# A change to a kernel

A Trainium2 kernel in Tile. Each change is traced through the code before it is run; then its result is given, and at the end why.

## The inputs

From the reference program:

~~~python
kernel_name = 'mk_prb_d2_jaxref_r8_7fa0b8'
~~~

The reference program's inputs, by name, type and shape:

~~~text
L0_attn_x: float32 [8, 512, 128]
L0_attn_Wk: float32 [128, 128]
L0_attn_Wq: float32 [128, 128]
L0_attn_Wv: float32 [128, 128]
L0_attn_Wo: float32 [128, 128]
L0_attn_bo: float32 [128]
L0_attn_kln_w: float32 [8]
L0_attn_kln_b: float32 [8]
L0_attn_qln_w: float32 [8]
L0_attn_qln_b: float32 [8]
L0_ffn_norm_gamma: float32 [128]
L0_ffn_slot_norm_gamma: float32 [128]
L0_ffn_slot_embeds: float32 [8, 64, 128]
L0_ffn_w1: float32 [8, 128, 512]
L0_ffn_b1: float32 [8, 512]
L0_ffn_w2: float32 [8, 512, 128]
L0_ffn_b2: float32 [8, 128]
L1_attn_w_q12: float32 [128, 256]
L1_attn_w_k12: float32 [128, 256]
L1_attn_w_v: float32 [128, 128]
L1_attn_lambda_q1: float32 [128]
L1_attn_lambda_k1: float32 [128]
L1_attn_lambda_q2: float32 [128]
L1_attn_lambda_k2: float32 [128]
L1_ffn_ln1_weight: float32 [128]
L1_ffn_ln1_bias: float32 [128]
L1_ffn_ln2_weight: float32 [128]
L1_ffn_ln2_bias: float32 [128]
L1_ffn_qkv_weight: float32 [256, 128]
L1_ffn_proj_weight: float32 [128, 128]
L1_ffn_router_weight: float32 [128, 8]
L1_ffn_moe_w1: float32 [8, 128, 512]
L1_ffn_moe_w2: float32 [8, 512, 128]
~~~

## The kernel

This version passes the check below. Parts that the changes do not touch are left out, as marked.

~~~python
import math
from contextlib import ExitStack
import concourse.bass as bass
import concourse.tile as tile
from concourse import mybir
from concourse.masks import make_identity
from concourse._compat import with_exitstack
F32 = mybir.dt.float32
I32 = mybir.dt.int32
U32 = mybir.dt.uint32
AF = mybir.ActivationFunctionType
ALU = mybir.AluOpType
AX = mybir.AxisListType
PSUM = bass.MemoryType.PSUM
DRAM = bass.MemoryType.DRAM
P = 128
EPS = 1e-5
NEG = -1.0e30
BIG = 3.0e38
@with_exitstack
def kernel_body(ctx: ExitStack, tc: tile.TileContext, a: dict, out: bass.AP):
    nc = tc.nc
    NB, T, D = a["L0_attn_x"].shape
    NI = T // P
    NT = NB * NI
    H, S = 16, 8
    G = H // 4
    NE, HID = 8, 512
    NHC = HID // P
    NS = 64
    NM = NE * NS // P
    HB = 4
    CAP = 1280
    NCT = CAP // P
    LAMBDA_INIT = 0.8
    W = D + 4
    FAR = 20000.0
    const = ctx.enter_context(tc.tile_pool(name="const", bufs=1))
    xpool = ctx.enter_context(tc.tile_pool(name="xpool", bufs=1))
    dram = ctx.enter_context(tc.tile_pool(name="dram", bufs=1, space=DRAM))
    small = ctx.enter_context(tc.tile_pool(name="small", bufs=3))
    ps = {}
    def psum_s(name):
        return ps["s"].tile([P, 2, 512], F32, tag="s", name=name)
    def psum_o(name, pool="o"):
        return ps[pool].tile([P, 512], F32, tag="o", name=name)
    def psum_t(name, pool="t"):
        return ps[pool].tile([P, 512], F32, tag="t", name=name)
    x_all = xpool.tile([P, NB, NI, D], F32, name="x_all")
    xn = xpool.tile([P, NB, NI, D], F32, name="xn")
# ... lines 51 to 55 left out
    wka = ffa.enter_context(tc.tile_pool(name="wkfa", bufs=2, side="right"))
    wkb = ffb.enter_context(tc.tile_pool(name="wkfb", bufs=2, side="right"))
    se = wkb.tile([P, NM, D], F32, name="se", bufs=1)
# ... lines 59 to 61 left out
    gcol = const.tile([P, 2], F32, name="gcol")
    for n, key in enumerate(("L0_ffn_norm_gamma", "L0_ffn_slot_norm_gamma")):
        nc.scalar.dma_start(out=gcol[:, n : n + 1], in_=a[key].unsqueeze(1))
    wqkv0 = const.tile([P, 3 * D], F32, name="wqkv0")
# ... lines 66 to 68 left out
    lnrow = const.tile([4, H, S], F32, name="lnrow")
# ... lines 70 to 73 left out
    wo0 = const.tile([P, D], F32, name="wo0")
    nc.sync.dma_start(out=wo0, in_=a["L0_attn_Wo"])
    w1_0 = wkb.tile([P, NE, HID], F32, name="w1_0", bufs=1)
    nc.sync.dma_start(out=w1_0, in_=a["L0_ffn_w1"].rearrange("e d h -> d e h"))
    w2_0 = wkb.tile([P, NE, NHC, D], F32, name="w2_0", bufs=1)
    nc.sync.dma_start(out=w2_0, in_=a["L0_ffn_w2"].rearrange("e (c p) d -> p e c d", p=P))
    b1c = wkb.tile([P, NE, NHC], F32, name="b1c", bufs=1)
    nc.sync.dma_start(out=b1c, in_=a["L0_ffn_b1"].rearrange("e (c p) -> p e c", p=P))
    b2c = wkb.tile([P, NM, D], F32, name="b2c", bufs=1)
# ... lines 83 to 87 left out
    def row_broadcast(ap, n, name):
        t = const.tile([P, n], F32, name=name)
        nc.sync.dma_start(out=t, in_=ap.unsqueeze(0).to_broadcast([P, n]))
        return t
    bo_bc = row_broadcast(a["L0_attn_bo"], D, "bo_bc")
    powers = const.tile([P, 2, NI], F32, name="powers")
    for n, v in enumerate((-0.5, -1.0)):
        nc.gpsimd.memset(powers[:, n], v)
    ident = const.tile([P, P], F32, name="ident")
    make_identity(nc, ident)
    cmask = const.tile([P, 512], F32, name="cmask")
# ... lines 99 to 103 left out
    def rsqrt(out_, in_, eps=EPS):
        if eps:
            nc.gpsimd.tensor_scalar(out=out_, in0=in_, scalar1=eps, scalar2=None, op0=ALU.add)
            in_ = out_
        nc.gpsimd.tensor_tensor(out=out_, in0=in_, in1=powers[:, 0, 0 : in_.shape[1]], op=ALU.pow)
    def newton_guess(y, v):
        nc.vector.tensor_scalar(
            out=y.bitcast(I32), in0=v.bitcast(I32), scalar1=-0.5, scalar2=1597463007.0,
            op0=ALU.mult, op1=ALU.add,
        )
    def transpose4(name, blocks, pool="t"):
        t = psum_t(name, pool)
        for k, blk in enumerate(blocks):
            nc.tensor.transpose(t[:, k * P : (k + 1) * P], blk, ident)
        return t
    xs = dram.tile([NE * CAP, W], F32, name="xs")
    l1p = {}
    def l1_load():
        for name, key, n in (("wv1", "L1_attn_w_v", D), ("wr", "L1_ffn_router_weight", NE)):
            l1p[name] = const.tile([P, n], F32, name=name)
            nc.sync.dma_start(out=l1p[name], in_=a[key])
        wqk = wkb.tile([P, 2, 2 * D], F32, name="wqk", bufs=1)
        for n, key in enumerate(("q12", "k12")):
            nc.sync.dma_start(out=wqk[:, n], in_=a["L1_attn_w_" + key])
        l1p["wqk"] = wqk
        cols = const.tile([P, 4], F32, name="cols")
        for n, key in enumerate(("ln1_weight", "ln1_bias", "ln2_weight", "ln2_bias")):
            nc.sync.dma_start(out=cols[:, n : n + 1], in_=a["L1_ffn_" + key].unsqueeze(1))
        l1p["cols"] = cols
        lam = wkb.tile([P, 4, D], F32, name="lam", bufs=1)
        for n, key in enumerate(("q1", "k1", "q2", "k2")):
            nc.sync.dma_start(
                out=lam[:, n], in_=a["L1_attn_lambda_" + key].unsqueeze(0).to_broadcast([P, D])
            )
        l1p["lam"] = lam
        wnat = wkb.tile([P, 3, D], F32, name="wnat", bufs=1)
        nc.sync.dma_start(out=wnat[:, 0:2], in_=a["L1_ffn_qkv_weight"].rearrange("(c p) d -> p c d", p=P))
        nc.sync.dma_start(out=wnat[:, 2], in_=a["L1_ffn_proj_weight"])
        l1p["wnat"] = wnat
        n = NE * CAP * W // P // 330
        l1p["fill"] = nc.sync.dma_start(
            out=xs.rearrange("(p r) d -> p (r d)", p=P).rearrange("p (n w) -> p n w", n=n),
            in_=cmask[:, 0:330].unsqueeze(1).to_broadcast([P, n, 330]),
        )
    def l1_fold():
        cols, lam, wnat = l1p["cols"], l1p["lam"], l1p["wnat"]
        lprod = lam[:, 0:4:2]
        nc.gpsimd.tensor_tensor(out=lprod, in0=lprod, in1=lam[:, 1:4:2], op=ALU.mult)
        lsum = const.tile([P, 2], F32, name="lsum")
        nc.vector.tensor_reduce(out=lsum, in_=lprod, axis=AX.X, op=ALU.add)
        nc.scalar.activation(lsum, lsum, AF.Exp)
        nlam = const.tile([P, 1], F32, name="nlam")
        nc.vector.tensor_tensor(out=nlam, in0=lsum[:, 1:2], in1=lsum[:, 0:1], op=ALU.subtract)
        nc.vector.tensor_scalar(out=nlam, in0=nlam, scalar1=-LAMBDA_INIT, scalar2=None, op0=ALU.add)
        l1p["nlam"] = nlam
        wqk = l1p["wqk"]
        t = transpose4("wqkT_p", [wqk[:, n, c * D : (c + 1) * D] for c in range(2) for n in range(2)])
        wqkT = wkb.tile([P, NI, D], F32, tag="xn2", name="wqkT", bufs=3)
        nc.scalar.copy(wqkT.rearrange("p k d -> p (k d)"), t)
        pm = psum_t("wm1_p")
        for c in range(2):
            nc.tensor.matmul(
                pm[:, c * D : (c + 1) * D], lhsT=wqkT[:, 2 * c], rhs=wqkT[:, 2 * c + 1], start=True, stop=True
            )
        l1p["wm"] = wm1 = const.tile([P, 2 * D], F32, name="wm1")
        nc.scalar.activation(wm1, pm[:, : 2 * D], AF.Identity, scale=D ** (-0.25))
        t = transpose4("wT_p", [wnat[:, k] for k in range(3)])
        qkvT = wkb.tile([P, 8, 32], F32, name="qkvT", bufs=1)
        nc.scalar.copy(qkvT.rearrange("p v c -> p (v c)"), t[:, : 2 * D])
        projT = const.tile([P, D], F32, name="projT")
# ... lines 174 to 178 left out
        sh = wkb.tile([P, 2, P], F32, name="sh", bufs=1)
        nc.vector.tensor_copy(sh, cols[:, 1:4:2].unsqueeze(2).to_broadcast([P, 2, P]))
        qkv2 = qkvT.rearrange("p v c -> p (v c)")
        pb = psum_t("shift_p")
        nc.tensor.matmul(pb[:, : 2 * D], lhsT=sh[:, 0], rhs=qkv2, start=True, stop=True)
        nc.tensor.matmul(pb[:, 2 * D : 2 * D + NE], lhsT=sh[:, 1], rhs=l1p["wr"], start=True, stop=True)
        bias = const.tile([P, 2 * D + NE], F32, name="bias")
        nc.scalar.copy(bias, pb[:, : 2 * D + NE])
        qkvw = const.tile([P, 2 * D], F32, name="qkvw")
        nc.vector.tensor_scalar(out=qkvw, in0=qkv2, scalar1=cols[:, 0:1], scalar2=None, op0=ALU.mult)
        wrw = const.tile([P, NE], F32, name="wrw")
        nc.vector.tensor_scalar(out=wrw, in0=l1p["wr"], scalar1=cols[:, 2:3], scalar2=None, op0=ALU.mult)
        l1p["projT"], l1p["bias"], l1p["qkvw"], l1p["wrw"] = projT, bias, qkvw, wrw
    def weave(*runs):
        runs = [list(r) for r in runs]
        while runs:
            for r in list(runs):
                if r[0] > 0:
                    r[0] -= 1
                elif next(r[1], "end") == "end":
                    runs.remove(r)
    fp = ExitStack()
    for k, n in (("o", 2), ("t", 6)):
        ps[k] = fp.enter_context(tc.tile_pool(name=f"ps_{k}", bufs=n, space=PSUM))
    ps["s"] = ps["t"]
    def in_order(start, end=None):
        free = mybir.DependencyInfo(mybir.DependencyClass.NoSync, mybir.DependencyReason.DATA)
        last = {}
        for ins in list(nc.cur_bb.bb.instructions)[start:end]:
            if ins.engine in engines:
                if ins.engine in last:
                    tc.add_manual_dep(ins, last[ins.engine], free, reason="order of the trace")
                last[ins.engine] = ins.name
    engines = (nc.tensor.engine, nc.vector.engine, nc.scalar.engine, nc.gpsimd.engine)
    mv_all = xpool.tile([P, NB, NI, 2], F32, name="mv_all")
    rs_all = xpool.tile([P, NB, 2, NI], F32, name="rs_all")
    def ln_rows(b):
        stt = small.tile([P, 4, 6], F32, tag="bn_st", name=f"st_x0_{b}")
        for i in range(NI):
            nc.vector.bn_stats(out=stt[:, i, :], in_=x_all[:, b, i])
            nc.vector.bn_aggr(out=mv_all[:, b, i, :], in_=stt[:, i, :])
    def ln_roots(b):
        rs, var = rs_all[:, b], mv_all[:, b, :, 1]
        nc.vector.tensor_scalar(out=rs[:, 0], in0=var, scalar1=EPS, scalar2=None, op0=ALU.add)
        nc.vector.scalar_tensor_tensor(
            out=rs[:, 1], in0=rs[:, 0], scalar=1e-24 / D, in1=var, op0=ALU.mult, op1=ALU.max
        )
        nc.gpsimd.tensor_tensor(
            out=rs, in0=rs, in1=powers[:, 0].unsqueeze(1).to_broadcast([P, 2, NI]), op=ALU.pow
        )
    def ln_apply0(b, n, out_):
        for i in range(NI):
            nc.vector.tensor_scalar(
                out=out_[:, i], in0=x_all[:, b, i], scalar1=mv_all[:, b, i, 0:1], scalar2=rs_all[:, b, n, i : i + 1],
                op0=ALU.subtract, op1=ALU.mult,
            )
    snT = wka.tile([P, NE * NS], F32, name="snT", bufs=1)
    sn = wkb.tile([P, NM, D], F32, name="sn", bufs=1)
    def slots_norm():
        ss = small.tile([P, 4], F32, tag="ss", name="ss_sn")
        for c in range(NM):
            nc.scalar.activation(sn[:, c], se[:, c], AF.Square, accum_out=ss[:, c : c + 1])
        nc.vector.tensor_scalar(out=ss, in0=ss, scalar1=1e-24, scalar2=1.0 / D, op0=ALU.max, op1=ALU.mult)
        ri = small.tile([P, 4], F32, tag="ri", name="ri_sn")
        rsqrt(ri, ss, 0.0)
        return ri
    def slots_in(ri):
        for c in range(NM):
            nc.vector.tensor_scalar(
                out=sn[:, c], in0=se[:, c], scalar1=ri[:, c : c + 1], scalar2=None, op0=ALU.mult
            )
        nc.vector.tensor_tensor(out=gcol[:, 1:2], in0=gcol[:, 0:1], in1=gcol[:, 1:2], op=ALU.mult)
        t = transpose4("snT_p", [sn[:, c] for c in range(NM)])
        nc.scalar.activation(snT, t, AF.Identity, scale=gcol[:, 1:2])
    ff = {}
    def soft(u, k, lhs, rhs, half):
        if k == 0:
            ff["sm", u] = small.tile([P, 4], F32, tag="sm", name=f"sm_{u}")
        for k in (k, k + 1):
            lg = psum_t(f"lg_{u}_{k}", half)
            nc.tensor.matmul(lg, lhsT=lhs(k), rhs=rhs, start=True, stop=True)
            nm = small.tile([P, 1], F32, tag="nm", name=f"nm_{u}_{k}")
            nc.vector.tensor_reduce(out=nm, in_=lg, axis=AX.X, op=ALU.max, negate=True)
            ff["ex", u, k] = ex = wka.tile([P, T], F32, tag="ex", name=f"ex_{u}_{k}", bufs=7)
            nc.scalar.activation(ex, lg, AF.Exp, bias=nm, accum_out=ff["sm", u][:, k : k + 1])
    def xn2_in(b):
        ff["xn2", b] = xn2 = wkb.tile([P, NI, D], F32, tag="xn2", name=f"xn2_{b}", bufs=3)
        ln_apply0(b, 1, xn2)
    def dispatch(b):
        u = f"d{b}"
        def start():
            t = transpose4(f"xn2T_p{b}", [ff["xn2", b][:, i] for i in range(NI)])
            ff["xn2T", b] = xn2T = wka.tile([P, T], F32, tag="xn2T", name=f"xn2T_{b}", bufs=NB)
            nc.scalar.copy(xn2T, t)
        def logits(k):
            soft(u, k, lambda c: snT[:, c * P : (c + 1) * P], ff["xn2T", b], "s")
        def scale(k):
            rd = small.tile([P, 2], F32, tag="rd", name=f"rd_{b}_{k}")
            nc.vector.reciprocal(rd, ff["sm", u][:, k : k + 2])
            for c in (k, k + 1):
                ex = ff["ex", u, c]
                nc.vector.tensor_scalar(
                    out=ex, in0=ex, scalar1=rd[:, c - k : c - k + 1], scalar2=None, op0=ALU.mult
                )
        def turn(k):
            if k == 0:
                ff["disp"] = wkb.tile([P, NI, NE * NS], F32, tag="disp", name=f"disp_{b}", bufs=1)
            for c in (k, k + 1):
                t = transpose4(f"dt_{b}_{c}", [ff["ex", u, c][:, i * P : (i + 1) * P] for i in range(NI)])
                nc.scalar.copy(ff["disp"][:, :, c * P : (c + 1) * P], t.rearrange("p (i m) -> p i m", i=NI))
        def end():
            r0 = b // HB
            if b % HB == 0:
                ff["slT", r0] = wkb.tile([P, NE, HB, NS], F32, tag="slT", name=f"slT_{r0}")
# ... lines 293 to 302 left out
    def combine(b, pool="s"):
        u = f"c{b}"
        def logits(k):
            xn2T = ff["xn2T", b]
            soft(u, k, lambda i: xn2T[:, i * P : (i + 1) * P], snT, pool)
        def turn(k):
            if k == 0:
                ff["comb", b] = wka.tile([P, NM, T], F32, tag="comb", name=f"comb_{b}")
                ff["rc", b] = rc = small.tile([P, NI], F32, tag="rc", name=f"rc_{b}")
                nc.vector.reciprocal(rc, ff["sm", u])
            for i in (k, k + 1):
                t = transpose4(f"ct_{b}_{i}", [ff["ex", u, i][:, c * P : (c + 1) * P] for c in range(NM)])
                (nc.vector.tensor_copy if i % 2 else nc.scalar.copy)(
                    ff["comb", b][:, :, i * P : (i + 1) * P], t.rearrange("p (c n) -> p c n", c=NM)
                )
        def end():
            pf = psum_o(f"pf_{b}") if pool == "s" else psum_t(f"pf_{b}")
            for i in range(NI):
                for c in range(NM):
# ... lines 322 to 331 left out
    def jobs(todo):
# ... lines 333 to 335 left out
        def rows_of(b):
            if b is not None and ("xn2", b) not in ff:
                xn2_in(b)
        def begin(b):
            if b is not None and b not in made:
                rows_of(b)
                made[b] = dispatch(b)
                made[b][0]()
        def after_(b):
            n = ds.index(b) + 1 if b in ds else len(ds)
            return ds[n] if n < len(ds) else None
        if todo[0][0] is dispatch:
            begin(ds[0])
        for kind, b in todo + [(None, None)]:
            new = made[b] if kind is dispatch else kind(b) if kind else None
            nxt = None
            if kind is dispatch:
                nxt = after_(b)
            elif kind and ds and b is not None:
                nxt = next((d for d in ds if d not in made), None)
            if new:
                new[1](0)
# ... lines 358 to 378 left out
    def slot_ffn(r0):
        slT = ff["slT", r0]
        ff["eo", r0] = eo = wka.tile([P, NM, HB, D], F32, tag="eo", name=f"eo_{r0}")
        def up(e):
            hT = wkb.tile([P, NHC, HB * NS], F32, tag="hT", name=f"hT_{r0}_{e}", bufs=4)
            for hp in range(NHC // 2):
                ph = psum_t(f"ph_{r0}_{e}_{hp}", "s")
                for k in range(2):
                    hc = 2 * hp + k
# ... lines 388 to 391 left out
                for k in range(2):
                    hc = 2 * hp + k
                    nc.scalar.activation(
                        hT[:, hc, :], ph[:, k * 256 : (k + 1) * 256], AF.Gelu, bias=b1c[:, e, hc : hc + 1]
                    )
            ff["hT", e] = hT
# ... lines 398 to 421 left out
    def chain(*gens):
        for g in gens:
            yield from g
    def pause(n):
        for _ in range(n):
            yield
    def rest_in():
        for b in range(3, NB):
            ln_rows(b)
            yield
            ln_roots(b)
            yield
    def late_in(bs):
        for b in bs:
            ln_apply0(b, 0, xn[:, b])
            yield
            nc.gpsimd.tensor_tensor(
                out=x_all[:, b], in0=x_all[:, b], in1=bo_bc.unsqueeze(1).to_broadcast([P, NI, D]), op=ALU.add
            )
            yield
    first = len(nc.cur_bb.bb.instructions)
    warm = psum_o("warm")
    for _ in range(5):
# ... lines 445 to 460 left out
    def attention_in():
        wm = const.tile([P, 2 * H], F32, name="wm")
# ... lines 463 to 468 left out
        rows = const.tile([P, H], F32, name="rows")
# ... lines 470 to 477 left out
        jrow = const.tile([P, 4], F32, name="jrow")
        nc.vector.tensor_reduce(out=jrow, in_=rows.rearrange("p (r j) -> p j r", r=4), axis=AX.X, op=ALU.add)
        jone = const.tile([P, 4], F32, name="jone")
# ... lines 481 to 483 left out
        lnc = const.tile([P, 4], F32, name="lnc")
        t = psum_t("lnc_p")
        nc.tensor.transpose(t[:, 0:4], lnrow.rearrange("n h s -> n (h s)"), ident[0:4, 0:4])
        nc.vector.tensor_copy(lnc, t[:, 0:4])
# ... lines 488 to 490 left out
        kw = const.tile([P, 4], F32, name="kw")
        nc.vector.tensor_scalar(out=kw, in0=jrow, scalar1=lnc[:, 2:3], scalar2=None, op0=ALU.mult)
        kb = const.tile([P, 4], F32, name="kb")
# ... lines 494 to 498 left out
    for _ in jobs([(combine, 0), (dispatch, 6), (combine, 1), (dispatch, 7)]):
# ... lines 500 to 503 left out
    sput = const.tile([P, 2, NT], U32, name="sput")
    place = const.tile([P, NT], F32, name="place")
    tri = const.tile([P, P], F32, name="tri")
    ones = const.tile([P, P], F32, name="ones")
    rev = const.tile([P, NI, NE], F32, name="rev")
    seen = const.tile([P, NT + 1, NE], F32, name="seen")
# ... lines 510 to 527 left out
        def __getattr__(self, op):
            def run(*args, **kw):
                n = max(math.prod(v.shape[1:]) for v in (*args, *kw.values()) if isinstance(v, bass.AP))
                room[0] -= 0.1 + 0.001 * n
                return getattr(nc.vector, op)(*args, **kw)
            return run
# ... lines 534 to 536 left out
        def __getattr__(self, op):
            def run(out_, in_, *args, **kw):
                spare[0] -= 0.17 + 0.0008 * math.prod(out_.shape[1:])
                return getattr(nc.scalar, op)(out_, in_, *args, **kw)
            return run
    act = Beside()
    def ln_stats(name, rows):
        stt = small.tile([P, 4, 6], F32, tag="bn_st", name=f"st_{name}")
        mv = small.tile([P, 4, 2], F32, tag="bn_mv", name=f"mv_{name}")
# ... lines 546 to 550 left out
        rs = small.tile([P, 4], F32, tag="bn_rs", name=f"rs_{name}")
        rsqrt(rs, mv[:, :, 1])
        nmr = small.tile([P, 4], F32, tag="nmr", name=f"nmr_{name}")
# ... lines 554 to 557 left out
    def ln_apply(outs, rows, rs, nmr):
        for k, (o, r) in enumerate(zip(outs, rows)):
            act.activation(o, r, AF.Identity, bias=nmr[:, k : k + 1], scale=rs[:, k : k + 1])
            yield 1, "act"
    passed = set()
    PRODS, BEHIND = 4, 1
    def after(what, s_):
        while s_ >= 0 and (what, s_) not in passed:
            yield 1, ""
    def lead(s_):
        wk, qkv = lw["wk"], lw["qkv"]
        n = s_ + 1
        def wt(tag, shape, **kw):
            return wk.tile([P] + shape, F32, tag=f"l_{tag}", name=f"l_{tag}_{s_}", **kw)
# ... lines 572 to 575 left out
        r2 = small.tile([P, 4], F32, tag="r2", name=f"r2_{s_}")
# ... lines 577 to 583 left out
        for ip in range(NI // 2):
            pq = psum_t(f"pqkv_{s_}_{ip}")
            for k in range(2):
                i = 2 * ip + k
                nc.tensor.matmul(
                    pq[:, k * 256 : (k + 1) * 256], lhsT=xnT[:, s_, i * P : (i + 1) * P], rhs=l1p["qkvw"],
                    start=True, stop=True,
                )
            for k in range(2):
                i = 2 * ip + k
                dve.scalar_tensor_tensor(
                    out=qkv[:, s_, i].rearrange("p v c s -> p (v c s)"), in0=pq[:, k * 256 : (k + 1) * 256],
                    scalar=r2[:, i : i + 1], in1=l1p["bias"][:, : 2 * D], op0=ALU.mult, op1=ALU.add,
                )
            if ip == 0:
                yield 1, "pe"
        yield 3, "pool"
        yield from after("sc", s_ - 2)
        sc = wt("sc", [NI * H, NB], bufs=2)
        q = qkv[:, s_, :, :, 0:2].rearrange("p i v r s -> p (i v) r s")
        def of(t, c):
            return qkv[:, t, :, :, c].rearrange("p i v s -> p (i v) s").unsqueeze(2).to_broadcast([P, NI * H2, 2, S])
        def prod(kind, t):
            return wt("prod", [NI * H2, 2, S], bufs=PRODS)
        def sum_q(t, pr):
            dve.tensor_reduce(
                out=sc[:, :, t], in_=pr.rearrange("p x r s -> p (x r) s"), axis=AX.X, op=ALU.add
            )
        behind = []
# ... lines 613 to 625 left out
        mx = wt("mx", [NI * H])
        dve.tensor_reduce(out=mx, in_=sc[:, :, :n], axis=AX.X, op=ALU.max)
        yield 1, "dve"
        dve.tensor_tensor(
            out=sc[:, :, :n], in0=sc[:, :, :n], in1=mx.unsqueeze(2).to_broadcast([P, NI * H, n]), op=ALU.subtract
        )
        yield 1, ""
        act.activation(sc[:, :, :n], sc[:, :, :n], AF.Exp)
        yield 3, "dve"
        dve.tensor_reduce(out=mx, in_=sc[:, :, :n], axis=AX.X, op=ALU.add)
        dve.reciprocal(mx, mx)
        yield from after("at1", s_ - 1)
# ... lines 638 to 641 left out
        for t in range(n):
            pr = prod("v", t) if t else at4
            nc.gpsimd.tensor_tensor(
                out=pr, in0=of(t, 3),
                in1=sc[:, :, t].rearrange("p (x r) -> p x r", r=2).unsqueeze(3).to_broadcast([P, NI * H2, 2, S]),
                op=ALU.mult,
            )
# ... lines 649 to 656 left out
        for pr in behind:
            dve.tensor_tensor(out=at4, in0=at4, in1=pr, op=ALU.add)
            yield 1, "dve"
        passed.add(("sc", s_))
        at3 = at1.rearrange("p i (h c) -> p (i h) c", c=S)
        dve.tensor_tensor(
# ... lines 663 to 671 left out
        yield 4, "pe"
        pp = psum_t(f"pp_{s_}")
        for i in range(NI):
            nc.tensor.matmul(
                pp[:, i * D : (i + 1) * D], lhsT=a1T[:, i * P : (i + 1) * P], rhs=l1p["projT"], start=True, stop=True
            )
        ha = wt("ha", [NI, D])
# ... lines 679 to 692 left out
        def rtile(name, shape=(NI, NE)):
            return small.tile([P] + list(shape), F32, tag=f"r_{name}", name=f"r_{name}_{s_}", bufs=1)
        def over_e(t):
            return t.unsqueeze(2).to_broadcast([P, NI, NE])
        yield from after("route", s_ - 1)
        pl = psum_t(f"pl_{s_}")
        for i in range(NI):
            nc.tensor.matmul(
                pl[:, i * NE : (i + 1) * NE], lhsT=zT[:, i * P : (i + 1) * P], rhs=l1p["wrw"], start=True, stop=True
            )
        lg = rtile("lg")
        dve.tensor_tensor(
            out=lg, in0=pl[:, : NI * NE].rearrange("p (i e) -> p i e", i=NI),
            in1=l1p["bias"][:, 2 * D :].unsqueeze(1).to_broadcast([P, NI, NE]), op=ALU.add,
        )
        pool = nc.gpsimd
# ... lines 709 to 725 left out
        dve.tensor_reduce(out=most[:, 1], in_=lg, axis=AX.X, op=ALU.max)
        ex = rtile("ex", (NI,))
        act.activation(ex, most[:, 1], AF.Exp)
        yield 1, "pool"
        pool.tensor_tensor(out=off, in0=lg, in1=over_e(most[:, 1]), op=ALU.subtract)
# ... lines 731 to 743 left out
        ns = slice(s_ * NI, (s_ + 1) * NI)
        pr = psum_t(f"prank_{s_}")[:, : NI * NE]
        rank = pr.rearrange("p (i e) -> p i e", i=NI)
        nc.tensor.matmul(pr, lhsT=ones, rhs=seen[:, ns].rearrange("p i e -> p (i e)"), start=True, stop=False)
# ... lines 748 to 752 left out
        at_ = rtile("at", (2, NI))
        dve.tensor_reduce(out=at_, in_=tmp, axis=AX.X, op=ALU.add)
        yield 1, "pool"
        w0 = rtile("w0", (NI,))
        pool.tensor_scalar(out=w0, in0=ex, scalar1=1.0, scalar2=None, op0=ALU.add)
        pool.tensor_tensor(out=w0, in0=w0, in1=powers[:, 1], op=ALU.pow)
        pool.tensor_tensor(out=z2[:, :, D], in0=ex, in1=w0, op=ALU.mult)
        pool.tensor_tensor(out=z2[:, :, D + 1], in0=w0, in1=z2[:, :, D], op=ALU.subtract)
        act.copy(z2[:, :, D + 2], place[:, ns])
# ... lines 762 to 772 left out
        for i in range(NI):
            m = s_ * NI + i
            for k in range(2):
# ... lines 776 to 781 left out
                tc.add_manual_dep(put.ins, l1p["fill"].ins.name, sync, reason="zeros come first")
# ... lines 783 to 786 left out
    with ExitStack() as at:
        pads = at.enter_context(tc.tile_pool(name="pads", bufs=1, reuse_waits="tile"))
        wkp = at.enter_context(tc.tile_pool(name="wkp", bufs=1, reuse_waits="tile"))
        PW = S + 1
        def v_of(t):
            return t[:, :, PW:].rearrange("p i (h z w) -> p i h z w", z=2, w=PW)[:, :, :, 0]
        vpads, mcols = [], []
        for n in range(3):
            t = pads.tile([P, NI, PW * (2 * H + 1)], F32, name=f"vpad{n}")
# ... lines 796 to 798 left out
        for n in range(4):
            t = pads.tile([P, NI, P], F32, name=f"mcol{n}")
# ... lines 801 to 803 left out
        NG = NI * 2 * H
        ORDER = (0, 2, 1, 3)
        st = {}
        def newton_step(name, eng, y, v):
            z = small.tile(list(y.shape), F32, tag="nw_z", name=f"nwz_{name}", bufs=2)
            eng.tensor_tensor(out=z, in0=y, in1=y, op=ALU.mult)
            eng.tensor_tensor(out=z, in0=z, in1=v, op=ALU.mult)
            eng.tensor_scalar(out=z, in0=z, scalar1=-0.5, scalar2=1.5, op0=ALU.mult, op1=ALU.add)
            eng.tensor_tensor(out=y, in0=y, in1=z, op=ALU.mult)
        def prep_xT(b):
            t = transpose4(f"xnT_{b}", [xn[:, b, i] for i in range(NI)])
            st["xnT", b] = wkp.tile([P, T], F32, tag="xnT", name=f"xnT_{b}")
            act.copy(st["xnT", b], t)
            st["qk", b] = wkp.tile([P, NI, 2 * H, S], F32, tag="qk", name=f"qk_{b}")
        def prep_qkv(b, i):
            pq = psum_t(f"pq_{b}_{i}")
            nc.tensor.matmul(
                pq[:, : 3 * D], lhsT=st["xnT", b][:, i * P : (i + 1) * P], rhs=wqkv0, start=True, stop=True
# ... lines 822 to 824 left out
            if i == 0:
                st["sq", b] = wkp.tile([P, NG, S], F32, tag="sq", name=f"sq_{b}")
# ... lines 827 to 833 left out
        def prep_var(b):
            s2 = small.tile([P, NG], F32, tag="s2", name=f"s2_{b}", bufs=2)
            dve.tensor_reduce(out=s2, in_=st["sq", b], axis=AX.X, op=ALU.add)
            nc.vector.tensor_scalar(out=s2, in0=s2, scalar1=1.0 / S, scalar2=EPS, op0=ALU.mult, op1=ALU.add)
            y = small.tile([P, NG], F32, tag="nw_y", name=f"nwy_{b}", bufs=2)
            newton_guess(y, s2)
            st["s2", b], st["rs", b] = s2, y
        def prep_rs(b, k):
            newton_step(f"{b}_{k}", nc.gpsimd if b else nc.vector, st["rs", b], st["s2", b])
        def prep_norm(b, n):
            rs = st["rs", b].rearrange("p (i h) -> p i h", i=NI)[:, :, n * H : (n + 1) * H]
            qk = st["qk", b][:, :, n * H : (n + 1) * H, :]
            (nc.gpsimd if b else nc.vector).tensor_tensor(
                out=qk, in0=qk, in1=rs.unsqueeze(3).to_broadcast([P, NI, H, S]), op=ALU.mult
            )
        def prep_T(b, n):
            qk = st["qk", b]
            t = transpose4(
                f"{'qk'[n]}T_p{b}", [qk[:, i, n * H : (n + 1) * H].rearrange("p h s -> p (h s)") for i in range(NI)]
            )
            if n == 0:
                st["qT", b] = wkp.tile([P, T], F32, tag="qT", name=f"qT_{b}", bufs=2)
                act.activation(st["qT", b], t, AF.Identity, bias=lnc[:, 1:2], scale=lnc[:, 0:1])
            else:
                st["kTp", b] = t
        def prep_k(b, j):
            k = wkp.tile([P, T], F32, tag="kj", name=f"kj_{b}_{j}", bufs=9)
            act.activation(k, st["kTp", b], AF.Identity, bias=kb[:, j : j + 1], scale=kw[:, j : j + 1])
            st["k", b, j] = k
        PREP = {
# ... lines 864 to 880 left out
        MSUB = ((3,), (2,), (1, 0))
        ESUB = ((0,), (1,), (2, 3))
        def m_head(g, k, r):
            b, j = g // G, ORDER[g % G]
            rr = slice(32 * r, 32 * r + 32)
            sc = psum_t(f"sm_{g}_{k}_{r}")
            o = 0
            for i in MSUB[k]:
                w = (i + 1) * P
                nc.tensor.matmul(
                    sc[:, o : o + w], lhsT=st["qT", b][rr, i * P : (i + 1) * P], rhs=st["k", b, j][rr, :w],
                    start=True, stop=True,
                )
# ... lines 894 to 896 left out
            for i in MSUB[k]:
                w = (i + 1) * P
                junk = wk.tile([P, T], F32, tag="junk", name=f"junk_{g}_{i}_{r}", bufs=1)
                nc.vector.tensor_tensor_reduce(
                    out=junk[:, :w], in0=sc[:, o : o + w], in1=cmask[:, 512 - w : 512],
                    scale=-1.0, scalar=BIG, op0=ALU.add, op1=ALU.min,
                    accum_out=mcols[2 * (b % 2) + (g % G) // 2][:, i, col : col + 1],
                )
                o += w
        def q2_make(b, half):
            t = transpose4(f"mT_{b}_{half}", [mcols[2 * (b % 2) + half][:, i] for i in range(NI)])
            q2 = wk.tile([P, T], F32, tag="q2", name=f"q2_{b}_{half}", bufs=3)
            dve.tensor_tensor(out=q2, in0=t, in1=st["qT", b], op=ALU.add)
            st["q2", b, half] = q2
        def e_head(g, k, r):
            b, j = g // G, ORDER[g % G]
            rr = slice(32 * r, 32 * r + 32)
            if r == 0:
                st["pt", g, k] = wke.tile([P, 4, T], F32, tag="pt", name=f"pt_{g}_{k}", bufs=3)
            sc = psum_t(f"se_{g}_{k}_{r}")
            o = 0
            for c in ESUB[k]:
                w = T - c * P
                nc.tensor.matmul(
                    sc[:, o : o + w], lhsT=st["k", b, j][rr, c * P : (c + 1) * P],
                    rhs=st["q2", b, (g % G) // 2][rr, c * P : T], start=True, stop=True,
                )
                o += w
            nc.scalar.activation(st["pt", g, k][:, r, :o], sc[:, :o], AF.Exp)
        def e_mask(g, k):
            pt = st["pt", g, k].rearrange("p r (z w) -> p r z w", z=2)
            n = len(ESUB[k])
            nc.gpsimd.affine_select(
                out=pt[:, :, :n, :P], in_=pt[:, :, :n, :P], pattern=[[0, 4], [0, n], [1, P]],
                compare_op=ALU.is_ge, fill=0.0, base=0, channel_multiplier=-1,
            )
        def av(g, k):
# ... lines 934 to 938 left out
            for c in ESUB[k]:
                w = T - c * P
                for r in range(4):
                    at_ = (2 * (4 * r + j) + 1 - second) * PW
                    nc.tensor.matmul(
                        po[32 * r : 32 * r + 2 * PW, c * P : T], lhsT=vpads[b % 3][:, c, at_ : at_ + 2 * PW],
                        rhs=pt[:, r, o : o + w], start=(c == 0 and not second), stop=(c == NI - 1 and second == 1),
                    )
                o += w
        def out_copy(h):
            osb = wke.tile([P, T], F32, tag="osb", name=f"osb_{h}", bufs=1)
            act.copy(osb, st["po", h])
            st["osb", h] = osb
        def out_att(h):
            b, j = h // 2, ORDER[2 * (h % 2)]
            if h % 2 == 0:
                st["att", b] = wke.tile([P, NI, D], F32, tag="att", name=f"att_{b}")
# ... lines 956 to 958 left out
            rec = small.tile([P, 4 * NI, 2], F32, tag="rec", name=f"rec_{h}")
# ... lines 960 to 964 left out
        def out_T(b):
            t = transpose4(f"attT_{b}", [st["att", b][:, i] for i in range(NI)])
            st["attT", b] = wke.tile([P, T], F32, tag="attT", name=f"attT_{b}", bufs=1)
            act.copy(st["attT", b], t)
        def out_x(b):
            pw = psum_t(f"pw_{b}")
            for i in range(NI):
                nc.tensor.matmul(
                    pw[:, i * D : (i + 1) * D], lhsT=st["attT", b][:, i * P : (i + 1) * P], rhs=wo0,
                    start=True, stop=True,
                )
            dve.tensor_tensor(
                out=x_all[:, b], in0=pw.rearrange("p (i d) -> p i d", i=NI), in1=x_all[:, b], op=ALU.add
            )
        AHEAD = 9
        N3 = 3 * NB * G
        fp.close()
        ps["t"] = at.enter_context(tc.tile_pool(name="ps_t0", bufs=7, space=PSUM))
        ps["o"] = at.enter_context(tc.tile_pool(name="ps_o0", bufs=1, space=PSUM))
        wk = at.enter_context(tc.tile_pool(name="wk0", bufs=2, reuse_waits="tile"))
        po_all = psum_o("po")
        nc.vector.memset(po_all, 0.0)
        def last_combine(b):
            return combine(b, "t")
        rest = jobs([(last_combine, b) for b in range(4, NB)])
        pieces = [lambda piece=piece: piece(0) for piece in PREP.values()]
        for what in "pcppppcpcpppcpcpccppppp":
            if what == "c":
                next(rest)
            else:
                pieces.pop(0)()
        routing_in()
        leads = []
        ROOM = 0.8
        SPARE, CAPA = 0.5, 1.0
        def step_leads(slot_, pe_free, pool_free, more, at_once=()):
            room[0] = min(room[0] + more, more)
            spare[0] = min(spare[0] + more * SPARE, CAPA * more)
            for r in sorted(leads, key=lambda r: bool(at_once) and r[2] == "put"):
                if slot_ < r[1] or (r[2] == "pe" and not pe_free) or (r[2] in ("pool", "put") and not pool_free):
                    continue
                if r[2] in ("dve", "row", "sum") and room[0] <= 0 or r[2] == "act" and spare[0] <= 0:
                    continue
                if r[2] in ("pool", "put"):
                    pool_free = False
                nxt = next(r[0], None)
                while nxt and nxt[0] == 1 and nxt[1] in at_once:
                    nxt = next(r[0], None)
                if nxt is None:
                    leads.remove(r)
                else:
                    r[1], r[2] = slot_ + nxt[0], nxt[1]
        for e_ in range(-AHEAD, N3 + 4):
            m_ = e_ + AHEAD
            if e_ == 0:
                for _ in rest:
                    pass
                ffa.close()
                lw["wk"] = l1.enter_context(tc.tile_pool(name="wkl", bufs=1, side="right", reuse_waits="tile"))
                lw["qkv"] = lw["wk"].tile([P, NB, NI, H2, 4, S], F32, name="l_qkv")
                wke = at.enter_context(tc.tile_pool(name="wke0", bufs=2, reuse_waits="tile"))
            ge, ke = e_ // 3, e_ % 3
            gm, km = m_ // 3, m_ % 3
            if e_ < 0:
                for n in range(4):
                    m_head(gm, km, n)
            for n in range(4):
                if 0 <= e_ < N3:
                    e_head(ge, ke, n)
                    if m_ < N3:
                        m_head(gm, km, (n + 2) % 4)
                piece = PREP.get((m_ % (3 * G), n))
                if gm // G + 1 < NB and piece is not None:
                    piece(gm // G + 1)
                if n == 1:
                    if m_ >= 7 and (m_ - 7) % 6 == 0 and m_ - 7 < N3:
                        u = (m_ - 7) // 6
                        q2_make(u // 2, u % 2)
                    if ge > 0 and ge % G == 0 and ke == 2:
                        out_T(ge // G - 1)
                    if ge >= G and ge % G == 1 and ke == 0:
                        out_x(ge // G - 1)
                        leads.append([lead(ge // G - 1), 4 * e_ + 4, ""])
                if n == 3:
                    if ke == 1 and ge % 2 == 0 and 0 < ge <= NB * G:
                        out_att(ge // 2 - 1)
                if e_ < 0:
                    next(rest, None)
                step_leads(4 * e_ + n, n == 1, n < 3, ROOM)
            if 0 <= e_ < N3:
                e_mask(ge, ke)
            if 0 <= e_ - 1 < N3:
                av((e_ - 1) // 3, (e_ - 1) % 3)
                if (e_ - 1) % 6 == 5:
                    out_copy((e_ - 1) // 6)
        in_order(first)
    with ExitStack() as l1b:
        df = ExitStack()
        for k, n in (("d", 3), ("o", 2), ("t", 3)):
            ps[k] = df.enter_context(tc.tile_pool(name=f"ps_{k}1", bufs=n, space=PSUM, reuse_waits="tile"))
        wpool = l1b.enter_context(tc.tile_pool(name="wpool", bufs=1, reuse_waits="tile"))
        w1_1 = wpool.tile([P, NE, HID], F32, name="w1_1")
        nc.sync.dma_start(out=w1_1, in_=a["L1_ffn_moe_w1"].rearrange("e d h -> d e h"))
        w2_1 = wpool.tile([P, NE, NHC, D], F32, name="w2_1")
        nc.sync.dma_start(out=w2_1, in_=a["L1_ffn_moe_w2"].rearrange("e (c p) d -> p e c d", p=P))
        cols = l1p["cols"]
        OUT = (1.0 - LAMBDA_INIT) * math.sqrt(D)
        dd = {}
        LATE = tuple(range(NB - 1, NB))
        wka = lw["wka"] = l1b.enter_context(tc.tile_pool(name="wka", bufs=2, reuse_waits="tile"))
        def diff_qk(b):
            for c in range(2):
                pq = psum_t(f"pqk_{b}_{c}")
                nc.tensor.matmul(
                    pq, lhsT=l1p["wm"][:, c * D : (c + 1) * D], rhs=xnT[:, b], start=True, stop=True
                )
                dd["qk", b, c] = o = wka.tile([P, T], F32, tag=f"qk1_{c}", name=f"qk1_{b}_{c}")
                nc.scalar.copy(o, pq)
                yield
        def diff_v(b):
            pv = psum_t(f"pv1_{b}")
            for i in range(NI):
                nc.tensor.matmul(
                    pv[:, i * D : (i + 1) * D], lhsT=xnT[:, b, i * P : (i + 1) * P], rhs=l1p["wv1"], start=True, stop=True
                )
            dd["v", b] = v = wka.tile([P, NI, D], F32, tag="v1", name=f"v1_{b}")
            nc.scalar.copy(v.rearrange("p i d -> p (i d)"), pv)
        def diff_scores(b, i):
            u = f"{b}_{i}"
            nm = small.tile([P, 2], F32, tag="nm", name=f"nm1_{u}")
            dd["ex", b, i] = ex = wka.tile([P, 2, T], F32, tag="ex1", name=f"ex1_{u}", bufs=4)
            if i == 0:
                dd["sm", b] = small.tile([P, NI, 2], F32, tag="sm1", name=f"sm1_{b}")
            sm = dd["sm", b][:, i]
            for k in range(2):
                sc = psum_t(f"s1_{u}_{k}", "d" if b not in LATE else "t")
                nc.tensor.matmul(
                    sc, lhsT=dd["qk", b, k][:, i * P : (i + 1) * P], rhs=xnT[:, b], start=True, stop=True
                )
                nc.vector.tensor_reduce(out=nm[:, k : k + 1], in_=sc, axis=AX.X, op=ALU.max, negate=True)
                nc.scalar.activation(ex[:, k, :], sc, AF.Exp, bias=nm[:, k : k + 1], accum_out=sm[:, k : k + 1])
                yield
        def diff_both(b, i):
            u = f"{b}_{i}"
            ex, sm = dd["ex", b, i], dd["sm", b][:, i]
            cc = small.tile([P, 1], F32, tag="cc", name=f"cc1_{u}")
            nc.vector.reciprocal(cc, sm[:, 1:2])
            nc.vector.scalar_tensor_tensor(
                out=cc, in0=sm[:, 0:1], scalar=l1p["nlam"], in1=cc, op0=ALU.mult, op1=ALU.mult
            )
            nc.vector.scalar_tensor_tensor(
                out=ex[:, 0, :], in0=ex[:, 1, :], scalar=cc, in1=ex[:, 0, :], op0=ALU.mult, op1=ALU.add
            )
        def diff_T(b, i):
            ex = dd["ex", b, i]
            t = transpose4(f"dT_p{b}_{i}", [ex[:, 0, c * P : (c + 1) * P] for c in range(NI)])
            dd["dT", b, i] = dT = wka.tile([P, T], F32, tag="dT", name=f"dT_{b}_{i}", bufs=3)
            nc.scalar.copy(dT, t)
        def diff_out(b, i):
            if i == 0:
                dd["po", b] = wka.tile([P, T], F32, tag="po1", name=f"po1_{b}") if b in LATE else psum_o(f"po1_{b}")
                dd["ss", b] = small.tile([P, NI], F32, tag="ss1", name=f"ss1_{b}")
            dT, ss = dd["dT", b, i], dd["ss", b]
            to = dd["po", b][:, i * D : (i + 1) * D]
            po = psum_t(f"po1_{b}_{i}")[:, :D] if b in LATE else to
            for c in range(NI):
                nc.tensor.matmul(
                    po, lhsT=dT[:, c * P : (c + 1) * P], rhs=dd["v", b][:, c], start=(c == 0), stop=(c == NI - 1),
                )
            if b in LATE:
                nc.vector.tensor_copy(to, po)
            junk = wka.tile([P, D], F32, tag="sqj1", name=f"sqj1_{b}_{i}")
            nc.scalar.activation(junk, po, AF.Square, scale=1.0 / OUT, accum_out=ss[:, i : i + 1])
            if i == NI - 1:
                dd["ri", b] = ri = small.tile([P, NI], F32, tag="ri1", name=f"ri1_{b}")
                sm0 = dd["sm", b][:, :, 0]
                nc.gpsimd.tensor_scalar(out=ri, in0=sm0, scalar1=D * EPS / OUT**2, scalar2=None, op0=ALU.mult)
                nc.gpsimd.tensor_tensor(out=ri, in0=ri, in1=sm0, op=ALU.mult)
                nc.gpsimd.tensor_tensor(out=ri, in0=ri, in1=ss, op=ALU.add)
                rsqrt(ri, ri, 0.0)
        def diff_end(b):
            po, ri = dd["po", b], dd["ri", b]
            for i in range(NI):
                if b in LATE:
                    nc.vector.tensor_scalar(
                        out=po[:, i * D : (i + 1) * D], in0=po[:, i * D : (i + 1) * D], scalar1=ri[:, i : i + 1],
                        scalar2=None, op0=ALU.mult,
                    )
                    continue
                nc.vector.scalar_tensor_tensor(
                    out=x_all[:, b, i], in0=po[:, i * D : (i + 1) * D], scalar=ri[:, i : i + 1],
                    in1=x_all[:, b, i], op0=ALU.mult, op1=ALU.add,
                )
            if b not in LATE:
                store(b)
        def diff(bs):
            us = [(b, i) for b in bs for i in range(NI)]
            yield from diff_qk(bs[0])
# ... lines 1163 to 1167 left out
            yield from diff_scores(*us[2])
            more = diff_qk(bs[1]) if len(bs) > 1 else iter(())
            for m, (b, i) in enumerate(us):
                diff_T(b, i)
                if m + 1 < len(us):
                    diff_both(*us[m + 1])
                if i == 1 and b - 1 in bs:
                    diff_end(b - 1)
                yield
# ... lines 1177 to 1180 left out
                yield
                if i == 1 and b + 1 in bs:
                    diff_v(b + 1)
                    yield
                if i == 2 and b + 2 in bs:
                    more = diff_qk(b + 2)
                for _ in range((1, 0, 1, 2)[i] if m else 4):
                    if next(more, "end") != "end":
                        yield
# ... lines 1190 to 1194 left out
        def store(b):
            bases.append(
                nc.sync.dma_start(out=out[b].rearrange("(i p) d -> p i d", p=P), in_=x_all[:, b]).ins.name
            )
        slot_ = 4 * (N3 + 4)
        tail = len(nc.cur_bb.bb.instructions)
        run = diff(range(LATE[0]))
        going = True
        while going or leads:
            going = next(run, "end") != "end"
            for _ in range(1):
                step_leads(slot_, True, True, 9.0, ('none',))
                slot_ += 1
        for b in LATE:
            store(b)
        l1.close()
        df.close()
        for k, n in (("s", 2), ("o", 2), ("t", 2)):
            ps[k] = l1b.enter_context(tc.tile_pool(name=f"ps_{k}2", bufs=n, space=PSUM, reuse_waits="tile"))
        wk = l1b.enter_context(tc.tile_pool(name="wkm", bufs=2))
        backs = [[]]
        ee = {}
        def rows_get(e):
            xe = wk.tile([P, NCT, W], F32, tag="xe", name=f"xe_{e}", bufs=3)
            rows = xs[e * CAP : (e + 1) * CAP].rearrange("(c p) d -> p c d", p=P)
            for c0, c1 in ((0, 4), (4, NCT)) if e == 0 else ((0, NCT),):
                get = nc.sync.dma_start(out=xe[:, c0:c1], in_=rows[:, c0:c1])
                for name in puts:
                    tc.add_manual_dep(get.ins, name, sync, reason="any token may be in this expert's slots")
            ee["xe", e] = xe
        def rows_in(e):
            xe = ee["xe", e]
            first = small.tile([P, NCT], F32, tag="first", name=f"first_{e}", bufs=2)
            nc.vector.tensor_scalar(
                out=first, in0=xe[:, :, D + 3], scalar1=float((NE - e) * CAP), scalar2=None, op0=ALU.is_equal
            )
            wt_ = small.tile([P, NCT], F32, tag="wt", name=f"wt_{e}", bufs=2)
            nc.vector.tensor_tensor(out=wt_, in0=first, in1=xe[:, :, D + 1], op=ALU.mult)
            nc.vector.tensor_tensor(out=wt_, in0=wt_, in1=xe[:, :, D], op=ALU.add)
            to = small.tile([P, NCT], U32, tag="to", name=f"to_{e}", bufs=4)
            nc.vector.tensor_scalar(out=to, in0=xe[:, :, D + 2], scalar1=FAR, scalar2=None, op0=ALU.add)
            ee["wt", e], ee["to", e] = wt_, to
        def expert_T(e, c0, n):
            w = n * P
            t = transpose4(f"xeT_p{e}_{c0}", [ee["xe", e][:, c0 + k, :D] for k in range(n)])
            ee["xeT", e, c0] = xeT = wk.tile([P, T], F32, tag="xeT", name=f"xeT_{e}_{c0}")
            nc.vector.tensor_scalar(
                out=xeT[:, :w], in0=t[:, :w], scalar1=cols[:, 2:3], scalar2=cols[:, 3:4], op0=ALU.mult, op1=ALU.add
            )
        def expert_up(e, c0, n, hp):
            w, xeT = n * P, ee["xeT", e, c0]
            if hp == 0:
                ee["hT", e, c0] = wk.tile([P, NHC, T], F32, tag="hTm", name=f"hTm_{e}_{c0}")
            ph = psum_s(f"phm_{e}_{c0}_{hp}")
            for k in range(2):
                hc = 2 * hp + k
                nc.tensor.matmul(
                    ph[:, k, :w], lhsT=w1_1[:, e, hc * P : (hc + 1) * P], rhs=xeT[:, :w], start=True, stop=True
                )
            nc.scalar.activation(ee["hT", e, c0][:, 2 * hp : 2 * hp + 2, :w], ph[:, :, :w], AF.Gelu)
        def expert_down(e, c0, n, ks):
            hT = ee["hT", e, c0]
            if c0 == 0 and ks[0] == 0:
                ee["es", e] = wk.tile([P, NCT, D], F32, tag="es", name=f"es_{e}", bufs=4)
# ... lines 1259 to 1270 left out
            for k in range(n):
# ... lines 1272 to 1276 left out
                back = nc.gpsimd.indirect_dma_start(
                    out=out_rows, out_offset=bass.IndirectOffsetOnAxis(ap=ee["to", e][:, c : c + 1], axis=0),
                    in_=es[:, c], in_offset=None, bounds_check=NB * T - 1, oob_is_err=False,
                    compute_op=ALU.add,
# ... lines 1281 to 1283 left out
                for name in backs[e] if e else bases:
                    tc.add_manual_dep(back.ins, name, sync, reason="a row is read and written by each addition")
                backs[e + 1].append(back.ins.name)
        late = diff(LATE)
        def late_steps(n):
            for _ in range(n):
                next(late, None)
        def late_add(e):
# ... lines 1292 to 1294 left out
            for b in LATE:
                add = nc.gpsimd.dma_start(
                    out=out[b].rearrange("(i p) d -> p i d", p=P),
                    in_=dd["po", b].rearrange("p (i d) -> p i d", i=NI), accum_op=ALU.add,
                )
                for name in backs[e + 1]:
                    tc.add_manual_dep(add.ins, name, sync, reason="a row is read and written by each addition")
                new.append(add.ins.name)
            backs[e + 1] = new
        BLOCKS = [(e, c0, min(4, NCT - c0)) for e in range(NE) for c0 in range(0, NCT, 4)]
        AFTER = 6
# ... lines 1306 to 1313 left out
        for m, (e, c0, n) in enumerate(BLOCKS):
            if c0 == 0 and e + 2 < NE:
                rows_get(e + 2)
            half = range(n // 2), range(n // 2, n)
            if m == 0:
                expert_down(e, c0, n, range(n))
            for hp in range(2):
                if m + 1 < len(BLOCKS):
                    expert_up(*BLOCKS[m + 1], hp)
                if hp == 1 and m + 2 < len(BLOCKS):
                    if BLOCKS[m + 2][1] == 0:
                        rows_in(BLOCKS[m + 2][0])
                    expert_T(*BLOCKS[m + 2])
                if m > 0:
                    expert_down(e, c0, n, half[hp])
                late_steps(((1,0)[hp]) if m >= 3 else 0)
            if e == AFTER and c0 + n == NCT:
                late_add(e)
        in_order(tail)
_INS = [
# ... lines 1334 to 1340 left out
_OUTS = [((8, 512, 128), "float32")]
def kernel(**inputs):
# ... lines 1343 to 1349 left out
    for name in _INS:
        v = _np.ascontiguousarray(inputs[name])
        arrays[f"in_{name}_dram"] = v
        aps[name] = nc.dram_tensor(
# ... lines 1354 to 1356 left out
    for i, (shape, dtype) in enumerate(_OUTS):
        dt = _mybir.dt.from_np(_np.dtype(dtype))
        outs.append(nc.dram_tensor(f"out_{i}_dram", shape, dt, kind="ExternalOutput").ap())
# ... lines 1360 to 1364 left out
~~~

## The check

Each version is built for the chip and then run in the instruction-level simulator with its race detector on. The run must end, and the outputs must be finite and agree with the reference within bounds. A version can fail by a data race, a semaphore race, a deadlock, NaN or inf, wrong values, a read of memory that it has not written, or a refusal by the build. The simulator fills memory that was never written with NaN and refuses most reads of bytes that still belong to an earlier tile. Tile gives a tile its slot at its first write; tiles of one tag take their slots in the order in which the code first writes them, while other ready work may be reordered; a deadlock over slots is found when the kernel is built.

## Change 1, to the kernel above

~~~diff
--- before.py
+++ after.py
@@ -1060,7 +1060,7 @@
         in_order(first)
     with ExitStack() as l1b:
         df = ExitStack()
-        for k, n in (("d", 3), ("o", 2), ("t", 3)):
+        for k, n in (("o", 2), ("t", 6)):
             ps[k] = df.enter_context(tc.tile_pool(name=f"ps_{k}1", bufs=n, space=PSUM, reuse_waits="tile"))
         wpool = l1b.enter_context(tc.tile_pool(name="wpool", bufs=1, reuse_waits="tile"))
         w1_1 = wpool.tile([P, NE, HID], F32, name="w1_1")
@@ -1092,32 +1092,36 @@
         def diff_scores(b, i):
             u = f"{b}_{i}"
             nm = small.tile([P, 2], F32, tag="nm", name=f"nm1_{u}")
-            dd["ex", b, i] = ex = wka.tile([P, 2, T], F32, tag="ex1", name=f"ex1_{u}", bufs=4)
+            dd["ex", b, i] = ex = wka.tile([P, T], F32, tag="ex1", name=f"ex1_{u}", bufs=4)
             if i == 0:
                 dd["sm", b] = small.tile([P, NI, 2], F32, tag="sm1", name=f"sm1_{b}")
             sm = dd["sm", b][:, i]
             for k in range(2):
-                sc = psum_t(f"s1_{u}_{k}", "d" if b not in LATE else "t")
+                sc = psum_t(f"s1_{u}_{k}")
                 nc.tensor.matmul(
                     sc, lhsT=dd["qk", b, k][:, i * P : (i + 1) * P], rhs=xnT[:, b], start=True, stop=True
                 )
                 nc.vector.tensor_reduce(out=nm[:, k : k + 1], in_=sc, axis=AX.X, op=ALU.max, negate=True)
-                nc.scalar.activation(ex[:, k, :], sc, AF.Exp, bias=nm[:, k : k + 1], accum_out=sm[:, k : k + 1])
+                if k == 0:
+                    dd["ex0", b, i] = sc
+                nc.scalar.activation(
+                    sc if k == 0 else ex, sc, AF.Exp, bias=nm[:, k : k + 1], accum_out=sm[:, k : k + 1]
+                )
                 yield
         def diff_both(b, i):
             u = f"{b}_{i}"
             ex, sm = dd["ex", b, i], dd["sm", b][:, i]
             cc = small.tile([P, 1], F32, tag="cc", name=f"cc1_{u}")
             nc.vector.reciprocal(cc, sm[:, 1:2])
+            nc.vector.tensor_scalar(
+                out=cc, in0=cc, scalar1=sm[:, 0:1], scalar2=l1p["nlam"], op0=ALU.mult, op1=ALU.mult
+            )
             nc.vector.scalar_tensor_tensor(
-                out=cc, in0=sm[:, 0:1], scalar=l1p["nlam"], in1=cc, op0=ALU.mult, op1=ALU.mult
-            )
-            nc.vector.scalar_tensor_tensor(
-                out=ex[:, 0, :], in0=ex[:, 1, :], scalar=cc, in1=ex[:, 0, :], op0=ALU.mult, op1=ALU.add
+                out=ex, in0=ex, scalar=cc, in1=dd["ex0", b, i], op0=ALU.mult, op1=ALU.add
             )
         def diff_T(b, i):
             ex = dd["ex", b, i]
-            t = transpose4(f"dT_p{b}_{i}", [ex[:, 0, c * P : (c + 1) * P] for c in range(NI)])
+            t = transpose4(f"dT_p{b}_{i}", [ex[:, c * P : (c + 1) * P] for c in range(NI)])
             dd["dT", b, i] = dT = wka.tile([P, T], F32, tag="dT", name=f"dT_{b}_{i}", bufs=3)
             nc.scalar.copy(dT, t)
         def diff_out(b, i):
~~~

### Trace

1. The hunks.
   - Pool hunk: `("d", 3), ("o", 2), ("t", 3)` becomes `("o", 2), ("t", 6)`. Tag "t" of `ps_t1` goes from 3 to 6 one-bank slots, and `ps["d"]` is no longer made.
   - `ex` hunk: the tile shrinks from `[P, 2, T]` to `[P, T]`, still tag `ex1` with 4 bufs.
   - `sc` hunk: `psum_t(f"s1_{u}_{k}")` takes pool "t" for every b.
   - Exp hunk: for k == 0 the output is `sc` itself, in PSUM, remembered as `dd["ex0", b, i]`. For k == 1 it is `ex`.
   - `diff_both` hunk: `cc` comes from a `tensor_scalar` with two pointer scalars, and the sum reads `ex` and the PSUM tile.
   - `diff_T` hunk: the slices lose an index.

2. PSUM space. Before, 3 + 2 + 3 = 8 banks; after, 2 + 6 = 8. A [P, 512] F32 tile is 2048 bytes, one bank. This fits the 8 banks. The only printed use of "d" was in `diff_scores`, and that line is replaced. Closed as far as printed lines show.

3. Is the new Exp legal? ScalarE reads `sc` and writes it in place, fp32, at the same addresses. The Trainium skill's PSUM page allows ScalarE to read PSUM and write 4-byte dtypes there. `accum_out` is an SBUF column and `bias` an SBUF column. `tensor_reduce` on VectorE reads the raw scores before this, ordered through `nm`, so the maximum is not taken from exponentials. Legal.

4. Is the new `scalar_tensor_tensor` legal? `in0=ex` is in SBUF and `in1=dd["ex0", b, i]` in PSUM, so one tensor input comes from PSUM; the skill's limit is one. The output is SBUF. In `tensor_scalar`, `sm[:, 0:1]` and `l1p["nlam"]` are both F32 [P, 1], and the skill requires only that two pointer scalars share a dtype.

5. Arithmetic. Before: ex0 + ex1 · (s0 · nlam / s1). Now `cc` = (1/s1) · s0 · nlam, and `ex` = ex1 · cc + ex0. The factors are the same. `diff_T` reads `ex[:, c * P : (c + 1) * P]`, the sum. The values agree.

6. What has changed in lifetimes? Before, each `sc` died at its own Exp. Now the k = 0 tile holds a "t" slot until `diff_both(b, i)` reads it. The question is whether "t" always has enough slots, and in which pool.

7. First run, `run = diff(range(LATE[0]))`, so b = 0..6, with `ps_t1` of 6 slots. The loop at trip m does `diff_T(us[m])`, then `diff_both(us[m+1])`. The visible prologue reaches `diff_scores(*us[2])` before trip m = 0, so ex0 of us[1] and us[2] are both open there: 2 slots held, 4 left for k = 1 scores, `transpose4`, `pqk`, `pv1` and the leads' `pq`, `pp`, `pl`, `prank`. Lines 1163 to 1167 and 1177 to 1180 are left out, so the exact middle trips are not formed. At about two or three held out of 6, no shortage is shown. Middle trips, for example us[5] = (1, 1), look the same.

8. Second run, `late = diff(LATE)`, b = 7 only. `LATE = tuple(range(NB - 1, NB))` = (7,). Before it is stepped, `df.close()` ends `ps_t1`, and
   `for k, n in (("s", 2), ("o", 2), ("t", 2)):` rebinds `ps["t"]` to `ps_t2` with 2 slots. `psum_t` looks up `ps[pool]` at call time, so every late score tile comes from a pool of 2. The old code used "t" here too for late b, but its tiles died at Exp.

9. Run the late prologue by hand. us = [(7,0), (7,1), (7,2), (7,3)]. The part that scores us[0] and us[1] and does `diff_both(us[0])` is in the left-out lines 1163 to 1167. The printed loop, however, fixes where us[1] is combined: at m = 0, `diff_both(*us[m + 1])`, after `yield from diff_scores(*us[2])`.
   - On entry to `diff_scores(7, 2)`: ex0 of (7,1) is open in one slot, say A. Its reader is `diff_both(7, 1)`, not yet traced.
   - k = 0: `s1_7_2_0` takes the other slot, B, and keeps it until `diff_both(7, 2)`, at m = 1.
   - k = 1: `s1_7_2_1` needs a third slot. A frees only after `diff_both(7, 1)`; B only after `diff_both(7, 2)`.

10. Could `diff_both(7, 1)` simply be moved ahead by the scheduler? It depends on data already complete: `ex` of (7,1), `sm`, `nlam`. But `in_order(tail)` runs over all instructions from `tail` on, including the late ones, and links each VectorE instruction to the one traced before it:
   `tc.add_manual_dep(ins, last[ins.engine], free, reason="order of the trace")`.
   On VectorE the `tensor_reduce` of `s1_7_2_1` is traced before `diff_both(7, 1)`. So the chain is: matmul of `s1_7_2_1` waits for a slot; its `tensor_reduce` waits for the matmul; `diff_both(7, 1)` waits behind that reduce; the slot waits for `diff_both(7, 1)`. That is a cycle.

11. Does something break the cycle? Between the late steps, `expert_T` also calls `transpose4` with pool "t" and needs a slot, evacuated by VectorE; that only adds demand. `late_steps` runs one step at hp = 0 for m >= 3, so `diff_scores(7, 2)` and m = 0 are separated by expert blocks whose `expert_T` transposes would also starve. The slot is bound at first write, and tiles of a tag are first written in code order, so the k = 1 tile cannot be skipped. Nothing printed releases A earlier.

12. Even the weaker case holds: with two ex0 tiles open, `diff_T(7, 0)` at m = 0 asks for a "t" slot for its transposes ahead of `diff_both(7, 1)`. That one alone could be waited out, as `diff_both` does not need it, but it is never reached.

13. Remaining place: the ACT write into PSUM and the VectorE read are of one tile, so the dependencies are tracked by Tile; no unordered access appears.

14. Weighing. The operands, values and banks hold. The late diff in the pool of two holds two open exponentials and then asks for a third slot, whose release is ordered behind the request itself. This occurs on every schedule because the engine order is pinned, and it would be met when the schedule is built. The forecast is a deadlock over the "t" slots.

Verdict before the run: it deadlocks (chance of passing: 4 in 100).

### Result

The version deadlocked.

~~~text
DeadlockException: Deadlock detected!
Tile xe_6_10146 (needed by I-10147, InstDMACopy from kernel.py::1225) is waiting for a slot of tag 'xe' of pool 'wkm' (bufs=3); all of that tag's slots are held by xe_3_9679, xe_4_9833, xe_5_9989.
Tile xeT_p3_4_9970 (needed by I-9971, InstMatmult from kernel.py::117) is waiting for a slot of tag 't' of pool 'ps_t2' (bufs=2); all of that tag's slots are held by s1_7_0_0_9853, s1_7_1_0_9962.
If the tiles on a line above must be live at the same time, raise bufs= for their tag or give some of them another tag.
  line 1364, in kernel: with _tile.TileContext(nc) as tc:
~~~

## Trying a fix

Steps 8 to 10 found this fault. The run meets it one request earlier: s1_7_0_0 and s1_7_1_0 fill both slots of ps_t2, and the expert transpose xeT_p3_4 is refused, as step 11 feared. The xe_6 line follows. Late exponentials need room in SBUF.

~~~diff
--- before.py
+++ after.py
@@ -1104,7 +1104,9 @@
                 nc.vector.tensor_reduce(out=nm[:, k : k + 1], in_=sc, axis=AX.X, op=ALU.max, negate=True)
                 if k == 0:
-                    dd["ex0", b, i] = sc
+                    dd["ex0", b, i] = (
+                        wka.tile([P, T], F32, tag="ex0", name=f"ex0_{u}", bufs=4) if b in LATE else sc
+                    )
                 nc.scalar.activation(
-                    sc if k == 0 else ex, sc, AF.Exp, bias=nm[:, k : k + 1], accum_out=sm[:, k : k + 1]
+                    dd["ex0", b, i] if k == 0 else ex, sc, AF.Exp, bias=nm[:, k : k + 1], accum_out=sm[:, k : k + 1]
                 )
                 yield
~~~

For b = 7 every score tile again dies at its own Exp, so two slots suffice as before the change; b = 0 to 6 keep the exponential in PSUM. Four ex0 tiles serve four late blocks without reuse. With ex1 they take 4 · 2048 + 4 · 2048 = 16384 bytes per partition, the old ex1 total. The refused transpose belongs to the late part, so the first run was likely scheduled. A race or fault hidden later remains a small risk. Chance of passing: 90 in 100.

The patched version passed the check.

The run confirms that late k = 0 exponentials in SBUF cure the deadlock over "t"; the patched version was not run on a chip. The first try's "one request earlier" is false: the requests of `s1_7_1_1`, `s1_7_2_0` and further expert transposes also lie between. For b = 7 the patch gives up the exponential held in PSUM, and its four `ex0` tiles take back the SBUF that the smaller `ex1` saved. No other printed place needs mending.

## Why change 1 failed

The deciding rule comes from the message and the code: when every slot of a tag is held, and each release is ordered behind a request for one of those slots, the request is never met.

Before the change, both exponentials went to `ex[:, k, :]` in SBUF. Each late score tile was therefore done with after its own Exp, and no slot waited for `diff_both`.

On a chip. The build stops while the instructions are being ordered, so no program exists and nothing reaches a chip.

The trace in hindsight. Steps 6, 8 and 10 decided it: a k = 0 tile that outlives its Exp, the two-slot `ps_t2`, and the VectorE order pinned by `in_order(tail)`.

The tiles named were wrong. In step 9, "`s1_7_2_0` takes the other slot, B" and "`s1_7_2_1` needs a third slot" describe a point that is never reached: the tile of (7, 0) is still open when that of (7, 1) takes the second slot. In step 11, "that only adds demand" is wrong, because the `expert_T` transpose is itself the request that cannot be met.

Step 10 has the pinned order right, but its chain, "matmul of `s1_7_2_1` waits for a slot", is not the cycle that occurred. The VectorE instruction held back is the read in `diff_both(7, 0)`. It likely stands in the left-out prologue of `diff`, traced after the transpose, and so waits behind `expert_T`'s own `tensor_scalar`. Step 14 repeats the error where it has the late diff itself ask "for a third slot".

Steps 7 and 9 rested on the left-out prologue; step 9 in effect took the tile of (7, 0) as already freed. The pass of the patched version, which keeps `ps_t1` at 6 slots with the exponentials of b = 0 to 6 in PSUM, bears out step 7's reading of the first run.

To carry over. When a change makes a PSUM tile live past its first consumer, count the open tiles in every pool its name is later rebound to. Include other users of the tag that are traced between the tile's write and its last read.
